# A change to a kernel

A Trainium2 kernel in raw Bass. Each change is traced through the code before it is run; then its result is given, and at the end why.

## The inputs

From the reference program:

~~~python
kernel_name = 'mk_decoder_preln_d1_seqx_r8_1f55f2'
~~~

The reference program's inputs, by name, type and shape:

~~~text
x: float32 [4, 256, 256]
ctx_512: float32 [4, 1601, 64]
L0_attn_wq: float32 [2048, 256]
L0_attn_wk: float32 [512, 256]
L0_attn_wv: float32 [512, 256]
L0_attn_wo: float32 [256, 2048]
L0_xattn_Wq: float32 [256, 256]
L0_xattn_Wkv_expand: float32 [512, 64]
L0_xattn_Wout: float32 [256, 256]
L0_ffn_w_gate: float32 [256, 1024]
L0_ffn_w_up: float32 [256, 1024]
L0_ffn_w_down: float32 [1024, 256]
~~~

## The kernel

This version passes the check below. Parts that the changes do not touch are left out, as marked.

~~~python
from contextlib import ExitStack
import numpy as np
import concourse.bass as bass
from concourse import mybir
ALU = mybir.AluOpType
ACT = mybir.ActivationFunctionType
AX = mybir.AxisListType
F32 = mybir.dt.float32
BF16 = mybir.dt.bfloat16
P = 128
B, S, D = 4, 256, 256
KT = D // P
TT = S // P
H, KV, HD = 32, 8, 64
R = H // KV
HALF = HD // 2
WIN = 32
QB = 32
NQB = S // QB
WK = QB + WIN
PAIRS = KV // 2
GROUPS = KV // 4
QG = GROUPS * R
RG = QG + GROUPS
XH, XD, L = 16, 16, 64
HG = XH * XD // P
HPT = P // XD
XU0, XU1 = 4, 8
XU = XU0 + XU1
UNITS = NQB + XU
FF = 1024
# ... lines 32 to 56 stand in the diff
    batches, m = divmod(n, RG)
    return batches * (4 * GROUPS + 2 * QG) + (4 * m if m <= GROUPS else 4 * GROUPS + 2 * (m - GROUPS))
def build(nc, x, ctxT, wqk, wv, wo, xwq, xwk, xwv, xwo, wgu, wd, trig, masks, ident, rowmask, out):
    es = ExitStack()
    with es:
        def sb(name, shape, dt=F32):
            return es.enter_context(nc.sbuf_tensor(name, shape, dt))
        def sem(name):
            return es.enter_context(nc.semaphore(name))
        wqk_sb = sb("wqk_sb", [P, KT, RG, 2, P])
        wv_sb = sb("wv_sb", [P, KT, KV * HD])
        wo_sb = sb("wo_sb", [P, PAIRS, R, D])
        xwq_sb = sb("xwq_sb", [P, KT, D])
        xwk_sb = sb("xwk_sb", [L, D])
        xwv_sb = sb("xwv_sb", [L, D])
# ... lines 72 to 88 stand in the diff
        rstd = sb("rstd", [P, 3, TT])
        xn = sb("xn", [P, 3, TT, D])
        xnT = sb("xnT", [P, 3, KT, S])
        rope = sb("rope", [P, 2, 2, 2, S])
# ... lines 93 to 96 left out
        prob = sb("prob", [P, ND, 512])
        mx = sb("mx", [P, ND, 8])
        total = sb("total", [P, ND, 8])
        inv = sb("inv", [P, ND, 8])
        pT = sb("pT", [P, 2, 512])
        ctx_sb = sb("ctx_sb", [L, S])
        k2T = sb("k2T", [P, HG, S])
        k2d = sb("k2d", [P, HG, HPT, S])
        v2z = sb("v2z", [P, TT, XH, 2 * XD])
# ... lines 106 to 118 stand in the diff
        s_wo, s_xw, s_wgu, s_wd = s_wrest
        s_xln = sem("s_xln")
        s_xres = sem("s_xres")
        s_ctx = sem("s_ctx")
        s_zero = sem("s_zero")
        s_cbf = sem("s_cbf")
        s_filled = [sem(f"s_filled{k}") for k in range(NM)]
        s_drained = [sem(f"s_drained{k}") for k in range(NM)]
        s_stats = sem("s_stats")
        s_mom = sem("s_mom")
        s_var = sem("s_var")
        s_rstd = sem("s_rstd")
        s_xn = sem("s_xn")
        s_addP = sem("s_addP")
        s_addV = sem("s_addV")
        s_score = sem("s_score")
        s_max = sem("s_max")
        s_sub = sem("s_sub")
        s_exp = sem("s_exp")
        s_sum = sem("s_sum")
        s_inv = sem("s_inv")
        s_norm = sem("s_norm")
        s_tr = sem("s_tr")
        s_pT = sem("s_pT")
# ... lines 143 to 149 stand in the diff
        s_part = sem("s_part")
        s_wins = sem("s_wins")
        s_kept = sem("s_kept")
        s_out = sem("s_out")
# ... lines 154 to 156 left out
        def half_banks(name, b):
            return bank(name, b).rearrange("p (t n) -> p t n", t=2)
        def wait_filled(eng, name, b):
            k, n = ring_use(name, b)
            eng.wait_ge(s_filled[k], n + 1)
        def wait_drained(eng, name, b):
            k, n = ring_use(name, b)
            eng.wait_ge(s_drained[k], n + 1)
        def wait_before(eng, name, b):
            wait_drained(eng, name, b - 1 if not isinstance(b, int) or b else None)
        def filled(name, b):
            return s_filled[ring_use(name, b)[0]]
        def drained(name, b):
            return s_drained[ring_use(name, b)[0]]
        block = es.enter_context(nc.Block())
        @block.sync
        def _(sp):
# ... lines 174 to 192 stand in the diff
            sp.dma_start(wgu_sb[:], wgu).then_inc(s_wgu, 16)
            sp.dma_start(wd_sb[:], wd).then_inc(s_wd, 16)
            for b in range(B):
# ... lines 196 to 207 stand in the diff
            def claim(name, b):
                k, n = ring_use(name, b)
                if not (isinstance(n, int) and n == 0):
                    pe.wait_ge(s_drained[k], n)
            def transpose_norm(name, b, which, n):
                claim(name, b)
                pe.wait_ge(s_xn, n)
                o = half_banks(name, b)
                for k in range(KT):
                    for t in range(TT):
                        mm = pe.transpose(o[:, k, t * P:(t + 1) * P], xn[:, which, t, k * P:(k + 1) * P],
                                          ident_sb[:])
                mm.then_inc(filled(name, b), 1)
            def rope_group(name, b, g):
                claim(name, b)
                o = half_banks(name, b)
                for half in range(2):
                    for k in range(KT):
                        mm = pe.matmul(o[:, half, :], wqk_sb[:, k, g, half, :], xnT[:, 0, k, :],
                                       start=(k == 0), stop=(k == KT - 1))
                mm.then_inc(filled(name, b), 1)
            def v_tile(name, b, t):
                claim(name, b)
                for k in range(KT):
                    mm = pe.matmul(bank(name, b), xnT[:, 0, k, t * P:(t + 1) * P], wv_sb[:, k, :],
                                   start=(k == 0), stop=(k == KT - 1))
                mm.then_inc(filled(name, b), 1)
# ... lines 235 to 248 stand in the diff
                                       skip_group_check=True)
# ... lines 250 to 263 stand in the diff
                                   start=False, stop=True, skip_group_check=True)
                mm.then_inc(s_score, 1)
            def unit_transpose(b, i):
                u = UNITS * b + i
                pe.wait_ge(s_norm, u + 1)
# ... lines 269 to 273 left out
                mm.then_inc(s_tr, 1)
            def unit_values(b, i):
# ... lines 276 to 278 left out
                if i < NQB:
                    if i == 0:
                        wait_before(pe, "v0", b)
                        wait_before(pe, "v1", b)
                        if not (isinstance(b, int) and b == 0):
                            pe.wait_ge(s_o2T, b)
                    else:
                        pe.wait_ge(s_oT, NQB * b + i)
                    for p in range(PAIRS):
                        mm = pe.matmul(ps[:, BANK_O, p * P:(p + 1) * P], vb[:, i, p, :], pT_i[:, p, :],
                                       start=True, stop=True)
# ... lines 290 to 296 stand in the diff
                    for pair in range(2 - tile):
                        quad = (h0 + 2 * pair) % HPT // 2
                        o = ps[32 * quad:32 * quad + 32, BANK_O, :].rearrange("p (g s) -> p g s", g=HG)
# ... lines 300 to 308 left out
            def window_out(b, t):
                if t == 0:
                    claim("wo", b)
                pe.wait_ge(s_oT, NQB * b + NQB // TT * (t + 1))
                n = 0
                for p in range(PAIRS):
                    for r in range(R):
                        mm = pe.matmul(half_banks("wo", b)[:, t, :], qs[:, p, t * P:(t + 1) * P, r],
                                       wo_sb[:, p, r, :], start=(n == 0), stop=(n == H // 2 - 1))
                        n += 1
                if t == TT - 1:
# ... lines 320 to 343 stand in the diff
                for t in range(TT):
                    for g in range(HG):
                        mm = pe.matmul(half_banks("out", b)[:, t, :], o2T[:, g, t * P:(t + 1) * P],
                                       xwo_sb[:, g, :], start=(g == 0), stop=(g == HG - 1))
                mm.then_inc(filled("out", b), 1)
            def gate_up(b, c, j):
                for w, name in enumerate(("gate", "up")):
                    use = f"{name}{c}{j}"
                    claim(use, b)
                    for m in range(2):
                        for k in range(KT):
                            mm = pe.matmul(half_banks(use, b)[:, m, :], wgu_sb[:, k, w, c * 4 + 2 * j + m, :],
                                           xnT[:, 2, k, :], start=(k == 0), stop=(k == KT - 1))
                    mm.then_inc(filled(use, b), 1)
# ... lines 358 to 366 stand in the diff
                if c == FC - 1:
                    mm.then_inc(filled("down", b), 1)
            def batch(b, more):
# ... lines 370 to 429 stand in the diff
            pe.wait_ge(s_xw, 16 * 4)
            pe.wait_ge(s_wgu, 16)
            pe.wait_ge(s_wd, 16)
            for b in range(B):
                batch(b, b + 1 < B)
        @block.vector
        def _(dve):
            def layer_norm(src, which, n):
                for t in range(TT):
                    ins = dve.bn_stats(stats[:, which, t, :], src[:, t, :])
                ins.then_inc(s_stats, 1)
                dve.wait_ge(s_stats, n)
                for t in range(TT):
                    ins = dve.bn_aggr(moments[:, which, t, :], stats[:, which, t, :])
                ins.then_inc(s_mom, 1)
                dve.wait_ge(s_mom, n)
                dve.tensor_scalar(vareps[:, which, :], moments[:, which, :, 1], EPS, None,
                                  ALU.add).then_inc(s_var, 1)
                dve.wait_ge(s_rstd, n)
                for t in range(TT):
                    ins = dve.tensor_scalar(xn[:, which, t, :], src[:, t, :], moments[:, which, t, 0:1],
                                            rstd[:, which, t:t + 1], ALU.subtract, ALU.mult)
                ins.then_inc(s_xn, 1)
            def rope_group(name, b, g, n):
                wait_filled(dve, name, b)
                if n > 2:
                    dve.wait_ge(s_addP, pool_sums(n - 2))
                src = half_banks(name, b)
# ... lines 458 to 464 stand in the diff
                ring = (n - 1) % 2
                cos, sin = rope[:, ring, 0], rope[:, ring, 1]
                if g < QG:
                    G, r = g // R, g % R
                    for up in range(2):
                        rows = slice(64 * up, 64 * up + 64)
                        ins = dve.tensor_tensor(qs[64:128, 2 * G + up, :, r], cos[rows, 1, :], sin[rows, 0, :],
                                                ALU.add)
                else:
                    G = g - QG
                    for i in range(4):
                        rows = slice(32 * i, 32 * i + 32)
                        to = 64 + 32 * (i % 2)
                        ins = dve.tensor_tensor(kd[to:to + 32, 2 * G + i // 2, i % 2, WIN:], cos[rows, 1, :],
                                                sin[rows, 0, :], ALU.add)
                ins.then_inc(s_addV, 1)
            def unit_shape(i):
                return dict(g=8 if i < NQB else (4 if i - NQB < XU0 else 2))
            def unit_max(b, i):
                u = UNITS * b + i
# ... lines 485 to 490 stand in the diff
                    dve.wait_ge(s_tr, u - ND + 1)
                dve.tensor_tensor(prob[:, i % ND, :].rearrange("p (g k) -> p g k", g=g), src,
                                  mx[:, i % ND, 0:g].unsqueeze(2).broadcast_to([P, g, 512 // g]),
                                  ALU.subtract).then_inc(s_sub, 1)
            def unit_sum(b, i):
# ... lines 496 to 507 stand in the diff
                h = hidden[:, c, 2 * j:2 * j + 2, :]
                dve.tensor_tensor(h, h, half_banks(f"up{c}{j}", b), ALU.mult)\
                   .then_inc(drained(f"up{c}{j}", b), 1)
            def sparsify(b, c):
# ... lines 512 to 521 left out
                dve.tensor_tensor(part[:, 3, :], b13, b03, ALU.add).then_inc(s_part, 1)
                dve.wait_ge(s_part, n)
                dve.tensor_tensor(wins[:, 0, :], part[:, 0, :], b01, ALU.add)
                dve.tensor_tensor(wins[:, 1, :], part[:, 1, :], b01, ALU.subtract)
                dve.tensor_tensor(wins[:, 2, :], b23, part[:, 2, :], ALU.subtract)
                dve.tensor_tensor(wins[:, 3, :], part[:, 3, :], b23, ALU.add).then_inc(s_wins, 1)
# ... lines 528 to 599 stand in the diff
        def _(pool):
            def inverse_root(which, n):
                pool.wait_ge(s_var, n)
                pool.tensor_tensor(rstd[:, which, :], vareps[:, which, :], power[:], ALU.pow).then_inc(s_rstd, 1)
            def rope_sums(name, b, g, n):
                wait_drained(pool, name, b)
                ring = (n - 1) % 2
                cos, sin = rope[:, ring, 0], rope[:, ring, 1]
                done = pool_sums(n - 1)
                if g < QG:
                    G, r = g // R, g % R
                    for up in range(2):
                        if done + up:
# ... lines 613 to 619 stand in the diff
                        if done + i:
                            pool.wait_ge(s_addP, done + i)
# ... lines 622 to 628 stand in the diff
                pool.wait_ge(s_inv, u + 1)
# ... lines 630 to 674 stand in the diff
        def _(act):
            def copy_norm(name, b, which):
                wait_filled(act, name, b)
                act.activation(xnT[:, which], half_banks(name, b), ACT.Copy)\
                   .then_inc(drained(name, b), 1)
            def v_blocks(name, b, t):
                wait_filled(act, name, b)
                src = bank(name, b).rearrange("p (c e d) -> p c e d", c=PAIRS, e=2)
                for q in range(P // QB):
                    u = P // QB * t + q
                    for e in range(2):
                        for own in range(2):
                            if u + 1 - own >= NQB:
                                continue
                            to = 64 * e + WIN * own
                            ins = act.activation(vb[to:to + QB, u + 1 - own, :, e * HD:(e + 1) * HD],
                                                 src[q * QB:(q + 1) * QB, :, e, :], ACT.Copy)
# ... lines 692 to 700 stand in the diff
                if not (isinstance(b, int) and u < 2):
                    act.wait_ge(s_av, u - 1)
                act.activation(pT[:, i % 2, :], ps[:, BANK_PT + i % 2, :], ACT.Copy).then_inc(s_pT, 1)
            def unit_out(b, i):
                act.wait_ge(s_av, UNITS * b + i + 1)
# ... lines 706 to 744 stand in the diff
                    if i >= LAG_T:
                        unit_pT(b, NQB + i - LAG_T)
                act.wait_ge(s_av, UNITS * (b + 1))
# ... lines 748 to 750 left out
                for c in range(FC):
                    for j in range(2):
                        use = f"gate{c}{j}"
                        wait_filled(act, use, b)
                        if not (isinstance(b, int) and b == 0):
                            wait_filled(act, "down", b - 1)
                        act.activation(hidden[:, c, 2 * j:2 * j + 2, :], half_banks(use, b), ACT.Silu)\
                   .then_inc(drained(use, b), 1)
                    wait_drained(act, f"up{c}1", b)
# ... lines 760 to 786 stand in the diff
           L0_xattn_Wout, L0_ffn_w_gate, L0_ffn_w_up, L0_ffn_w_down):
    import concourse.bacc as bacc
    from concourse.bass_utils import run_bass_kernel_spmd
# ... lines 790 to 794 left out
    trig, masks, ident, rowmask = constants()
# ... lines 796 to 818 left out
~~~

## The check

Each version is built for the chip and then run in the instruction-level simulator with its race detector on. The run must end, and the outputs must be finite and agree with the reference within bounds. A version can fail by a data race, a semaphore race, a deadlock, NaN or inf, wrong values, a read of memory that it has not written, or a refusal by the build. The simulator fills memory that was never written with NaN and refuses most reads of bytes that still belong to an earlier tile.

## Change 1, to the kernel above

~~~diff
--- before.py
+++ after.py
@@ -32,25 +32,24 @@
 FC = FF // (4 * P)
 EPS = 1e-5
 MASKED = -1.0e37
-LAG_T, LAG_V = 2, 3
+LAG_T, LAG_V = 3, 4
 ND = 4
+X_FILL = {1: 2, 12: 3, 13: 4}
 BANK_S, BANK_PT, BANK_O, BANK_M = 0, 2, 4, 5
 NM = 3
-FIRST_USES = ["ln1", "k0", "k1", "v0", "v1"] + [f"q{g}" for g in range(QG)]
-USES = (["ln1", "k2", "v2", "wo", "k0", "k1", "v0", "ln2", "v1", "q2", "q0", "q1", "q2n",
-         "out", "q3", "q4", "q5", "ln3", "q6", "q7"]
+NEXT_USES = ["ln1", "k0", "k1", "v0", "v1"] + [f"q{g}" for g in range(QG)]
+USES = (["xk", "xv", "ln1", "k0", "wo", "k1", "v0", "v1", "q0", "ln2", "xq", "q1", "q2", "q3", "q4",
+         "out", "q5", "q6", "ln3"]
         + [f"{w}{c}{j}" for c in range(FC) for j in range(2) for w in ("gate", "up")]
-        + ["down"])
-QNAME = ["q0", "q1", "q2n", "q3", "q4", "q5", "q6", "q7"]
-FIRST_USES = ["ln1", "k0", "k1", "v0", "v1"] + QNAME
-LAST_USES = [u for u in USES if u not in FIRST_USES]
+        + ["q7", "down"])
+LAST_USES = [u for u in USES if u not in NEXT_USES]
 def ring_use(name, b):
     if b is None:
-        n = FIRST_USES.index(name)
+        n = NEXT_USES.index(name)
         return n % NM, n // NM
     last = isinstance(b, int) and b == B - 1
     n = (LAST_USES if last else USES).index(name)
-    before = len([m for m in range(len(FIRST_USES)) if m % NM == n % NM])
+    before = len([m for m in range(len(NEXT_USES)) if m % NM == n % NM])
     per = len([m for m in range(len(USES)) if m % NM == n % NM])
     return n % NM, b * per + (before + n // NM)
 def pool_sums(n):
@@ -72,17 +71,15 @@
         xwo_sb = sb("xwo_sb", [P, HG, D])
         wgu_sb = sb("wgu_sb", [P, KT, 2, FC * 4, P])
         wd_sb = sb("wd_sb", [P, FC * 4, D])
-        trig_sb = sb("trig_sb", [P, 3, S])
-        mask_sb = sb("mask_sb", [P, 4, 512], BF16)
+        trig_sb = sb("trig_sb", [P, 2, S])
+        mask_sb = sb("mask_sb", [P, 2 * WK + P], BF16)
+        mask_f = sb("mask_f", [P, 2 * WK + P])
         ident_sb = sb("ident_sb", [P, P])
         ident_bf = sb("ident_bf", [P, P], BF16)
         rowmask_sb = sb("rowmask_sb", [P, HPT])
         power = sb("power", [P, TT])
         x_ln = sb("x_ln", [P, TT, D])
         x_res = sb("x_res", [P, TT, D])
-        x1 = sb("x1", [P, TT, D])
-        x2 = sb("x2", [P, TT, D])
-        y = sb("y", [P, TT, D])
         stats = sb("stats", [P, 3, TT, 6])
         moments = sb("moments", [P, 3, TT, 2])
         vareps = sb("vareps", [P, 3, TT])
@@ -106,13 +103,14 @@
         q2T = sb("q2T", [P, HG, S])
         o2T = sb("o2T", [P, HG, S])
         hidden = sb("hidden", [P, FC, 4, S])
-        mask_f = hidden[:].rearrange("p c j s -> p (c j s)").rearrange("p (m n) -> p m n", m=4)
         mag = sb("mag", [P, 4, S])
         beats = sb("beats", [P, 6, S], BF16)
         part = sb("part", [P, 4, S], BF16)
         wins = sb("wins", [P, 4, S], BF16)
         ps = es.enter_context(nc.psum_tensor("ps", [P, 8, 512], F32))
-        s_const = sem("s_const")
+        s_ident = sem("s_ident")
+        s_trig = sem("s_trig")
+        s_masks = sem("s_masks")
         s_wqk = sem("s_wqk")
         s_wv = sem("s_wv")
         s_wrest = [sem(f"s_w{n}") for n in ("wo", "xattn", "gu", "d")]
@@ -143,7 +141,7 @@
         s_av = sem("s_av")
         s_oT = sem("s_oT")
         s_k2a = sem("s_k2a")
-        s_k2p = sem("s_k2p")
+        s_k2v = sem("s_k2v")
         s_o2T = sem("s_o2T")
         s_mag = sem("s_mag")
         s_beats = sem("s_beats")
@@ -174,19 +172,19 @@
             def load_x(b):
                 return x[b].rearrange("(t p) d -> p t d", p=P)
             sp.dma_start(x_ln[:], load_x(0)).then_inc(s_xln, 16)
-            sp.dma_start(ident_sb[:], ident).then_inc(s_const, 16)
+            sp.dma_start(ident_sb[:], ident).then_inc(s_ident, 16)
             for g in (QG, QG + 1):
                 sp.dma_start(wqk_sb[:, :, g], wqk[:, :, g]).then_inc(s_wqk, 16)
-            sp.dma_start(trig_sb[:], trig).then_inc(s_const, 16)
+            sp.dma_start(trig_sb[:], trig).then_inc(s_trig, 16)
             sp.dma_start(wv_sb[:], wv).then_inc(s_wv, 16)
-            for g in range(0, QG, 4):
-                sp.dma_start(wqk_sb[:, :, g:g + 4], wqk[:, :, g:g + 4]).then_inc(s_wqk, 16)
-            sp.dma_start(mask_f, masks).then_inc(s_const, 16)
-            sp.dma_start(rowmask_sb[:], rowmask).then_inc(s_const, 16)
-            sp.dma_start(x_res[:], load_x(0)).then_inc(s_xres, 16)
-            sp.dma_start(ctx_sb[:], ctxT[0]).then_inc(s_ctx, 16)
+            for g in range(0, QG, 2):
+                sp.dma_start(wqk_sb[:, :, g:g + 2], wqk[:, :, g:g + 2]).then_inc(s_wqk, 16)
+            sp.dma_start(mask_f[:], masks).then_inc(s_masks, 16)
+            sp.dma_start(rowmask_sb[:], rowmask).then_inc(s_masks, 16)
             sp.dma_start(xwk_sb[:], xwk).then_inc(s_xw, 16)
             sp.dma_start(xwv_sb[:], xwv).then_inc(s_xw, 16)
+            sp.dma_start(ctx_sb[:], ctxT[0]).then_inc(s_ctx, 16)
+            sp.dma_start(x_res[:], load_x(0)).then_inc(s_xres, 16)
             sp.dma_start(wo_sb[:], wo).then_inc(s_wo, 16)
             sp.dma_start(xwq_sb[:], xwq).then_inc(s_xw, 16)
             sp.dma_start(xwo_sb[:], xwo).then_inc(s_xw, 16)
@@ -196,12 +194,13 @@
                 if b + 1 < B:
                     sp.wait_ge(s_xn, 3 * b - 1 if b else 1)
                     sp.dma_start(x_ln[:], load_x(b + 1)).then_inc(s_xln, 16)
-                    wait_drained(sp, "wo", b)
-                    sp.dma_start(x_res[:], load_x(b + 1)).then_inc(s_xres, 16)
-                    wait_filled(sp, "v2", b)
+                    wait_filled(sp, "xv", b)
                     sp.dma_start(ctx_sb[:], ctxT[b + 1]).then_inc(s_ctx, 16)
                 wait_drained(sp, "down", b)
-                sp.dma_start(out[b].rearrange("(t p) d -> p t d", p=P), y[:]).then_inc(s_out, 16)
+                sp.dma_start(out[b].rearrange("(t p) d -> p t d", p=P), x_res[:]).then_inc(s_out, 16)
+                if b + 1 < B:
+                    sp.wait_ge(s_out, 16 * (b + 1))
+                    sp.dma_start(x_res[:], load_x(b + 1)).then_inc(s_xres, 16)
             sp.wait_ge(s_out, 16 * B)
         @block.tensor
         def _(pe):
@@ -235,14 +234,20 @@
             def unit_scores(b, i):
                 u = UNITS * b + i
                 if not (isinstance(b, int) and u < 2):
-                    pe.wait_ge(s_sub, u - 1)
+                    if i < 2:
+                        pe.wait_ge(s_exp, u - 1)
+                    elif i < NQB + 2:
+                        pe.wait_ge(s_sub, NQB * b + i - 1)
+                    else:
+                        pe.wait_ge(s_exp, u - 1)
                 o = ps[:, BANK_S + i % 2, :]
                 if i < NQB:
                     if i == 0:
                         pe.wait_ge(s_addP, pool_sums(RG) * (b + 1))
                         pe.wait_ge(s_addV, RG * (b + 1))
-                    pe.matmul(o, ident_bf[:], mask_sb[:, 0 if i == 0 else 1, :], start=True, stop=False,
-                              skip_group_check=True)
+                    at = 0 if i == 0 else WK
+                    pe.matmul(o, ident_bf[:], mask_sb[:, at:at + WK].unsqueeze(1).broadcast_to([P, KV, WK]),
+                              start=True, stop=False, skip_group_check=True)
                     for p in range(PAIRS):
                         mm = pe.matmul(o[:, p * P:(p + 1) * P], qs_rows[:, p, i * P:(i + 1) * P],
                                        kd[:, p, :, i * QB:i * QB + WK], start=False, stop=(p == PAIRS - 1),
@@ -250,14 +255,15 @@
                 else:
                     j = i - NQB
                     if j == 0:
-                        wait_drained(pe, "q2", b)
+                        wait_drained(pe, "xq", b)
                         pe.wait_ge(s_k2a, b + 1)
                     if j == XU0 // HG:
-                        pe.wait_ge(s_k2p, b + 1)
+                        pe.wait_ge(s_k2v, b + 1)
                     tile = 0 if j < XU0 else 1
                     n = 4 if tile == 0 else 2
                     h0 = j * 4 if tile == 0 else (j - XU0) * 2
-                    pe.matmul(o, ident_bf[:], mask_sb[:, 2 + tile, :], start=True, stop=False,
+                    pe.matmul(o.rearrange("p (g k) -> p g k", g=n)[:, :, tile * P:(tile + 1) * P], ident_bf[:],
+                              mask_sb[:, 2 * WK:].unsqueeze(1).broadcast_to([P, n, P]), start=True, stop=False,
                               skip_group_check=True)
                     mm = pe.matmul(o, q2T[:, h0 // HPT, tile * P:(tile + 1) * P],
                                    k2d[:, h0 // HPT, h0 % HPT:h0 % HPT + n, 0:(tile + 1) * P],
@@ -290,7 +296,7 @@
                 else:
                     j = i - NQB
                     if j == 0:
-                        wait_drained(pe, "v2", b)
+                        wait_drained(pe, "xv", b)
                         pe.wait_ge(s_oT, NQB * (b + 1))
                     tile = 0 if j < XU0 else 1
                     h0 = j * 4 if tile == 0 else (j - XU0) * 2
@@ -320,24 +326,24 @@
                     mm.then_inc(filled("wo", b), 1)
             def latent_kv(b):
                 pe.wait_ge(s_ctx, 16 * (b + 1))
-                claim("k2", b)
+                claim("xk", b)
                 for g in range(HG):
-                    mm = pe.matmul(half_banks("k2", b)[:, g, :], xwk_sb[:, g * P:(g + 1) * P], ctx_sb[:],
+                    mm = pe.matmul(half_banks("xk", b)[:, g, :], xwk_sb[:, g * P:(g + 1) * P], ctx_sb[:],
                                    start=True, stop=True)
-                mm.then_inc(filled("k2", b), 1)
-                claim("v2", b)
+                mm.then_inc(filled("xk", b), 1)
+                claim("xv", b)
                 for t in range(TT):
-                    mm = pe.matmul(half_banks("v2", b)[:, t, :], ctx_sb[:, t * P:(t + 1) * P], xwv_sb[:],
+                    mm = pe.matmul(half_banks("xv", b)[:, t, :], ctx_sb[:, t * P:(t + 1) * P], xwv_sb[:],
                                    start=True, stop=True)
-                mm.then_inc(filled("v2", b), 1)
+                mm.then_inc(filled("xv", b), 1)
             def cross_q(b):
-                claim("q2", b)
+                claim("xq", b)
                 wait_drained(pe, "ln2", b)
                 for g in range(HG):
                     for k in range(KT):
-                        mm = pe.matmul(half_banks("q2", b)[:, g, :], xwq_sb[:, k, g * P:(g + 1) * P],
+                        mm = pe.matmul(half_banks("xq", b)[:, g, :], xwq_sb[:, k, g * P:(g + 1) * P],
                                        xnT[:, 1, k, :], start=(k == 0), stop=(k == KT - 1))
-                mm.then_inc(filled("q2", b), 1)
+                mm.then_inc(filled("xq", b), 1)
             def cross_out(b):
                 claim("out", b)
                 pe.wait_ge(s_o2T, b + 1)
@@ -358,9 +364,9 @@
             def down(b, c):
                 if c == 0:
                     claim("down", b)
-                pe.wait_ge(s_kept, FC * b + c + 1)
-                for t in range(TT):
-                    for j in range(4):
+                for j in range(4):
+                    pe.wait_ge(s_kept, 4 * (FC * b + c) + j + 1)
+                    for t in range(TT):
                         mm = pe.matmul(half_banks("down", b)[:, t, :], hidden[:, c, j, t * P:(t + 1) * P],
                                        wd_sb[:, c * 4 + j, :], start=(c == 0 and t == 0 and j == 0),
                                        stop=(c == FC - 1 and j == 3), skip_group_check=True)
@@ -370,60 +376,65 @@
                 for i in range(NQB + LAG_V):
                     if i < NQB:
                         unit_scores(b, i)
-                    if i == 3 and more:
-                        transpose_norm("ln1", b, 0, 3 * (b + 1) + 1 - 2)
-                    if i == NQB:
+                    if i == 1:
                         latent_kv(b)
+                    if i == 4 and more:
+                        transpose_norm("ln1", b, 0, 3 * b + 2)
                     if LAG_T <= i < NQB + LAG_T:
                         unit_transpose(b, i - LAG_T)
-                    if i == NQB + 2:
+                    if i == 8 and more:
+                        wait_drained(pe, "ln1", b)
+                        rope_group("k0", b, QG)
+                    if i == 9:
                         window_out(b, 0)
+                    if i == 10 and more:
+                        rope_group("k1", b, QG + 1)
+                    if i == 11 and more:
+                        v_tile("v0", b, 0)
                     if i >= LAG_V:
                         unit_values(b, i - LAG_V)
                 window_out(b, 1)
                 if more:
-                    wait_drained(pe, "ln1", b)
-                    rope_group("k0", b, QG)
-                    rope_group("k1", b, QG + 1)
-                    v_tile("v0", b, 0)
+                    v_tile("v1", b, 1)
+                    rope_group("q0", b, 0)
                 transpose_norm("ln2", b, 1, 3 * b + (3 if more else 2))
-                if more:
-                    v_tile("v1", b, 1)
                 cross_q(b)
+                if more:
+                    rope_group("q1", b, 1)
                 for i in range(XU + LAG_V):
                     if i < XU:
                         unit_scores(b, NQB + i)
-                    if i >= XU and more:
-                        rope_group(QNAME[i - XU], b, i - XU)
                     if LAG_T <= i < XU + LAG_T:
                         unit_transpose(b, NQB + i - LAG_T)
+                    if i in X_FILL and more:
+                        rope_group(f"q{X_FILL[i]}", b, X_FILL[i])
                     if i >= LAG_V:
                         unit_values(b, NQB + i - LAG_V)
                 cross_out(b)
                 if more:
-                    for g in range(3, 6):
-                        rope_group(QNAME[g], b, g)
+                    rope_group("q5", b, 5)
+                    rope_group("q6", b, 6)
                 transpose_norm("ln3", b, 2, 3 * b + (4 if more else 3))
-                if more:
-                    for g in range(6, QG):
-                        rope_group(QNAME[g], b, g)
                 wait_drained(pe, "ln3", b)
                 for c in range(FC):
                     for j in range(2):
                         gate_up(b, c, j)
+                if more:
+                    rope_group("q7", b, 7)
                 for c in range(FC):
                     down(b, c)
-            pe.wait_ge(s_const, 16 * 4)
+            pe.wait_ge(s_ident, 16)
             transpose_norm("ln1", None, 0, 1)
             wait_drained(pe, "ln1", None)
-            pe.wait_ge(s_wqk, 16 * (GROUPS + 2))
+            pe.wait_ge(s_wqk, 16 * GROUPS)
             rope_group("k0", None, QG)
             rope_group("k1", None, QG + 1)
             pe.wait_ge(s_wv, 16)
             v_tile("v0", None, 0)
             v_tile("v1", None, 1)
+            pe.wait_ge(s_wqk, 16 * (GROUPS + QG // 2))
             for g in range(QG):
-                rope_group(QNAME[g], None, g)
+                rope_group(f"q{g}", None, g)
             pe.wait_ge(s_cbf, 2)
             pe.wait_ge(s_zero, 3)
             pe.wait_ge(s_wo, 16)
@@ -458,7 +469,7 @@
                 ring = (n - 1) % 2
                 cos, sin = rope[:, ring, 0], rope[:, ring, 1]
                 dve.tensor_tensor(cos, src, trig_sb[:, 0:1, :].broadcast_to([P, 2, S]), ALU.mult)
-                dve.tensor_tensor(sin, src, trig_sb[:, 1:3, :], ALU.mult)\
+                dve.tensor_tensor(sin, src, trig_sb[:, 1:2, :].broadcast_to([P, 2, S]), ALU.mult)\
                    .then_inc(drained(name, b), 1)
             def rope_sums(name, b, g, n):
                 wait_drained(dve, name, b)
@@ -485,6 +496,9 @@
                 g = unit_shape(i)["g"]
                 src = ps[:, BANK_S + i % 2, :].rearrange("p (g k) -> p g k", g=g)
                 dve.wait_ge(s_score, u + 1)
+                if i >= NQB:
+                    dve.tensor_reduce(mx[:, i % ND, 0:g], src, AX.X, ALU.max, negate=True).then_inc(s_max, 1)
+                    return
                 dve.tensor_reduce(mx[:, i % ND, 0:g], src, AX.X, ALU.max).then_inc(s_max, 1)
                 dve.wait_ge(s_max, u + 1)
                 if not (isinstance(b, int) and u < ND):
@@ -496,12 +510,19 @@
                 u = UNITS * b + i
                 g = unit_shape(i)["g"]
                 dve.wait_ge(s_exp, u + 1)
-                dve.tensor_reduce(total[:, i % ND, 0:g], prob[:, i % ND, :].rearrange("p (g k) -> p g k", g=g),
-                                  AX.X, ALU.add).then_inc(s_sum, 1)
-                dve.wait_ge(s_sum, u + 1)
+                if i < NQB:
+                    dve.tensor_reduce(total[:, i % ND, 0:g],
+                                      prob[:, i % ND, :].rearrange("p (g k) -> p g k", g=g),
+                                      AX.X, ALU.add).then_inc(s_sum, 1)
+                    dve.wait_ge(s_sum, NQB * b + i + 1)
                 if not (isinstance(b, int) and u < ND):
                     dve.wait_ge(s_norm, u - ND + 1)
                 dve.reciprocal(inv[:, i % ND, 0:g], total[:, i % ND, 0:g]).then_inc(s_inv, 1)
+            def cross_keys(b):
+                wait_drained(dve, "xk", b)
+                for h in range(HPT):
+                    ins = dve.tensor_scalar(k2d[:, 1, h, :], k2T[:, 1, :], rowmask_sb[:, h:h + 1], None, ALU.mult)
+                ins.then_inc(s_k2v, 1)
             def chunk_values(b, c, j):
                 wait_filled(dve, f"up{c}{j}", b)
                 wait_drained(dve, f"gate{c}{j}", b)
@@ -528,72 +549,78 @@
                 dve.wait_ge(s_wins, n)
                 for j, (op, least) in enumerate(((ALU.is_ge, 2.0), (ALU.is_ge, 1.0), (ALU.is_ge, 0.0),
                                                  (ALU.is_le, 1.0))):
-                    ins = dve.scalar_tensor_tensor(hidden[:, c, j, :], wins[:, j, :], least, hidden[:, c, j, :],
-                                                   op, ALU.mult)
-                ins.then_inc(s_kept, 1)
+                    dve.scalar_tensor_tensor(hidden[:, c, j, :], wins[:, j, :], least, hidden[:, c, j, :],
+                                             op, ALU.mult).then_inc(s_kept, 1)
             def add_out(b):
                 wait_filled(dve, "down", b)
-                if not (isinstance(b, int) and b == 0):
-                    dve.wait_ge(s_out, 16 * b)
-                dve.tensor_tensor(y[:], half_banks("down", b), x2[:], ALU.add)\
+                dve.tensor_tensor(x_res[:], half_banks("down", b), x_res[:], ALU.add)\
                    .then_inc(drained("down", b), 1)
+            def next_group(name, b, g, k):
+                n = RG * (b + 1) + k
+                rope_group(name, b, g, n)
+                rope_sums(name, b, g, n)
             def batch(b, more):
-                for i in range(NQB + 1):
+                for i in range(NQB + LAG_V):
                     if i < NQB:
                         unit_max(b, i)
-                    if i >= 1:
+                    if 1 <= i <= NQB:
                         unit_sum(b, i - 1)
                     if i == 1 and more:
                         dve.wait_ge(s_xln, 16 * (b + 2))
                         layer_norm(x_ln, 0, 3 * b + 2)
+                    if i == 5:
+                        cross_keys(b)
+                    if i == 9 and more:
+                        next_group("k0", b, QG, 1)
+                    if i == 10 and more:
+                        next_group("k1", b, QG + 1, 2)
                 wait_filled(dve, "wo", b)
                 dve.wait_ge(s_xres, 16 * (b + 1))
-                dve.tensor_tensor(x1[:], half_banks("wo", b), x_res[:], ALU.add)\
+                dve.tensor_tensor(x_res[:], half_banks("wo", b), x_res[:], ALU.add)\
                    .then_inc(drained("wo", b), 1)
                 wait_drained(dve, "wo", b)
-                layer_norm(x1, 1, 3 * b + (3 if more else 2))
-                n = RG * (b + 1)
-                if more:
-                    for g in range(GROUPS):
-                        rope_group(f"k{g}", b, QG + g, n + g + 1)
-                        rope_sums(f"k{g}", b, QG + g, n + g + 1)
-                for i in range(XU + 1):
+                layer_norm(x_res, 1, 3 * b + (3 if more else 2))
+                if more:
+                    next_group("q0", b, 0, 3)
+                    next_group("q1", b, 1, 4)
+                for i in range(XU + LAG_V):
                     if i < XU:
                         unit_max(b, NQB + i)
-                    if i >= 1:
+                    if 1 <= i <= XU:
                         unit_sum(b, NQB + i - 1)
-                if more:
-                    for g in range(3):
-                        rope_group(QNAME[g], b, g, n + GROUPS + g + 1)
-                        rope_sums(QNAME[g], b, g, n + GROUPS + g + 1)
+                    if i in X_FILL and more:
+                        next_group(f"q{X_FILL[i]}", b, X_FILL[i], 3 + X_FILL[i])
                 wait_filled(dve, "out", b)
-                dve.tensor_tensor(x2[:], half_banks("out", b), x1[:], ALU.add)\
+                dve.tensor_tensor(x_res[:], half_banks("out", b), x_res[:], ALU.add)\
                    .then_inc(drained("out", b), 1)
                 wait_drained(dve, "out", b)
-                layer_norm(x2, 2, 3 * b + (4 if more else 3))
-                if more:
-                    for g in range(3, QG):
-                        rope_group(QNAME[g], b, g, n + GROUPS + g + 1)
-                        rope_sums(QNAME[g], b, g, n + GROUPS + g + 1)
+                layer_norm(x_res, 2, 3 * b + (4 if more else 3))
+                if more:
+                    next_group("q5", b, 5, 8)
+                    next_group("q6", b, 6, 9)
                 for c in range(FC):
                     for j in range(2):
                         chunk_values(b, c, j)
                     sparsify(b, c)
+                if more:
+                    next_group("q7", b, 7, 10)
                 add_out(b)
             dve.memset(power[:], -0.5).then_inc(s_zero, 1)
             dve.wait_ge(s_xln, 16)
             layer_norm(x_ln, 0, 1)
             dve.memset(v2z[:], 0.0).then_inc(s_zero, 1)
-            dve.wait_ge(s_const, 16 * 4)
+            dve.wait_ge(s_ident, 16)
             dve.tensor_copy(ident_bf[:], ident_sb[:]).then_inc(s_cbf, 1)
             dve.wait_ge(s_zero, 3)
+            dve.wait_ge(s_trig, 16)
             for g in range(GROUPS):
                 rope_group(f"k{g}", None, QG + g, g + 1)
                 rope_sums(f"k{g}", None, QG + g, g + 1)
-            dve.tensor_copy(mask_sb[:], mask_f).then_inc(s_cbf, 1)
             for g in range(QG):
-                rope_group(QNAME[g], None, g, GROUPS + g + 1)
-                rope_sums(QNAME[g], None, g, GROUPS + g + 1)
+                rope_group(f"q{g}", None, g, GROUPS + g + 1)
+                rope_sums(f"q{g}", None, g, GROUPS + g + 1)
+            dve.wait_ge(s_masks, 32)
+            dve.tensor_copy(mask_sb[:], mask_f[:]).then_inc(s_cbf, 1)
             for b in range(B):
                 batch(b, b + 1 < B)
         @block.gpsimd
@@ -613,7 +640,7 @@
                             pool.wait_ge(s_addP, done + up)
                         rows = slice(64 * up, 64 * up + 64)
                         pool.tensor_tensor(qs[0:64, 2 * G + up, :, r], cos[rows, 0, :], sin[rows, 1, :],
-                                           ALU.add).then_inc(s_addP, 1)
+                                           ALU.subtract).then_inc(s_addP, 1)
                 else:
                     G = g - QG
                     for i in range(4):
@@ -622,7 +649,7 @@
                         rows = slice(32 * i, 32 * i + 32)
                         to = 32 * (i % 2)
                         pool.tensor_tensor(kd[to:to + 32, 2 * G + i // 2, i % 2, WIN:], cos[rows, 0, :],
-                                           sin[rows, 1, :], ALU.add).then_inc(s_addP, 1)
+                                           sin[rows, 1, :], ALU.subtract).then_inc(s_addP, 1)
             def unit_norm(b, i):
                 u = UNITS * b + i
                 g = 8 if i < NQB else (4 if i - NQB < XU0 else 2)
@@ -630,45 +657,49 @@
                 p = prob[:, i % ND, :].rearrange("p (g k) -> p g k", g=g)
                 pool.tensor_tensor(p, p, inv[:, i % ND, 0:g].unsqueeze(2).broadcast_to([P, g, 512 // g]),
                                    ALU.mult).then_inc(s_norm, 1)
+            def next_group(name, b, g, k):
+                rope_sums(name, b, g, RG * (b + 1) + k)
+            def after_sums(b, k):
+                pool.wait_ge(s_addP, pool_sums(RG) * (b + 1) + pool_sums(k))
             def batch(b, more):
-                pool.wait_ge(s_addP, pool_sums(RG) * (b + 1))
+                after_sums(b, 0)
                 for i in range(NQB):
                     if i == 1 and more:
                         inverse_root(0, 3 * b + 2)
                     unit_norm(b, i)
+                if more:
+                    pool.wait_ge(s_norm, UNITS * b + NQB)
+                    next_group("k0", b, QG, 1)
+                    next_group("k1", b, QG + 1, 2)
+                    after_sums(b, 2)
                 inverse_root(1, 3 * b + (3 if more else 2))
-                wait_drained(pool, "k2", b)
-                for h in range(HPT):
-                    ins = pool.tensor_scalar(k2d[:, 1, h, :], k2T[:, 1, :], rowmask_sb[:, h:h + 1], None, ALU.mult)
-                ins.then_inc(s_k2p, 1)
-                n = RG * (b + 1)
-                if more:
-                    pool.wait_ge(s_k2p, b + 1)
-                    for g in range(GROUPS):
-                        rope_sums(f"k{g}", b, QG + g, n + g + 1)
-                    pool.wait_ge(s_addP, pool_sums(RG) * (b + 1) + pool_sums(GROUPS))
-                for i in range(XU):
-                    unit_norm(b, NQB + i)
-                if more:
-                    pool.wait_ge(s_norm, UNITS * (b + 1))
-                    for g in range(3):
-                        rope_sums(QNAME[g], b, g, n + GROUPS + g + 1)
-                    pool.wait_ge(s_addP, pool_sums(RG) * (b + 1) + pool_sums(GROUPS + 3))
+                if more:
+                    pool.wait_ge(s_rstd, 3 * b + 3)
+                    next_group("q0", b, 0, 3)
+                    next_group("q1", b, 1, 4)
+                    after_sums(b, 4)
+                for i in range(XU + LAG_V):
+                    if 1 <= i <= XU:
+                        unit_norm(b, NQB + i - 1)
+                    if i in X_FILL and more:
+                        pool.wait_ge(s_norm, UNITS * b + NQB + min(i, XU))
+                        g = X_FILL[i]
+                        next_group(f"q{g}", b, g, 3 + g)
+                        after_sums(b, 3 + g)
                 inverse_root(2, 3 * b + (4 if more else 3))
                 if more:
                     pool.wait_ge(s_rstd, 3 * b + 4)
-                    for g in range(3, QG):
-                        rope_sums(QNAME[g], b, g, n + GROUPS + g + 1)
+                    for g in range(5, QG):
+                        next_group(f"q{g}", b, g, 3 + g)
             pool.wait_ge(s_zero, 1)
             inverse_root(0, 1)
             pool.memset(kd[:], 0.0)
             pool.memset(vb[:], 0.0).then_inc(s_zero, 1)
             pool.wait_ge(s_zero, 3)
-            pool.wait_ge(s_const, 16 * 4)
             for g in range(GROUPS):
                 rope_sums(f"k{g}", None, QG + g, g + 1)
             for g in range(QG):
-                rope_sums(QNAME[g], None, g, GROUPS + g + 1)
+                rope_sums(f"q{g}", None, g, GROUPS + g + 1)
             for b in range(B):
                 batch(b, b + 1 < B)
         @block.scalar
@@ -692,9 +723,20 @@
                 ins.then_inc(drained(name, b), 1)
             def unit_exp(b, i):
                 u = UNITS * b + i
-                act.wait_ge(s_sub, u + 1)
-                p = prob[:, i % ND, :]
-                act.activation(p, p, ACT.Exp, scale=float((HD if i < NQB else XD) ** -0.5)).then_inc(s_exp, 1)
+                if i < NQB:
+                    act.wait_ge(s_sub, NQB * b + i + 1)
+                    act.activation(prob[:, i % ND, :], prob[:, i % ND, :], ACT.Exp, scale=HD ** -0.5)\
+                       .then_inc(s_exp, 1)
+                    return
+                act.wait_ge(s_max, u + 1)
+                act.wait_ge(s_tr, u - ND + 1)
+                g = 4 if i - NQB < XU0 else 2
+                k = 512 // g
+                for h in range(g):
+                    ins = act.activation(prob[:, i % ND, h * k:(h + 1) * k],
+                                         ps[:, BANK_S + i % 2, h * k:(h + 1) * k], ACT.Exp,
+                                         bias=mx[:, i % ND, h:h + 1], accum_out=total[:, i % ND, h:h + 1])
+                ins.then_inc(s_exp, 1)
             def unit_pT(b, i):
                 u = UNITS * b + i
                 act.wait_ge(s_tr, u + 1)
@@ -706,39 +748,42 @@
                 act.activation(qs_rows[:, :, i * P:(i + 1) * P],
                                ps[:, BANK_O, :].rearrange("p (c n) -> p c n", c=PAIRS), ACT.Copy).then_inc(s_oT, 1)
             def latent_kv(b):
-                wait_filled(act, "k2", b)
-                act.activation(k2T[:], half_banks("k2", b), ACT.Copy)\
-                   .then_inc(drained("k2", b), 1)
-                wait_filled(act, "v2", b)
-                src = half_banks("v2", b).rearrange("p t (h e d) -> p t h e d", h=XH // 2, e=2)
+                wait_filled(act, "xk", b)
+                act.activation(k2T[:], half_banks("xk", b), ACT.Copy)\
+                   .then_inc(drained("xk", b), 1)
+                wait_filled(act, "xv", b)
+                src = half_banks("xv", b).rearrange("p t (h e d) -> p t h e d", h=XH // 2, e=2)
                 for e in range(2):
                     for t in range(TT):
                         ins = act.activation(v2z[:, t, e::2, e * XD:(e + 1) * XD], src[:, t, :, e, :], ACT.Copy)
-                ins.then_inc(drained("v2", b), 1)
+                ins.then_inc(drained("xv", b), 1)
+            def cross_keys(b, h):
+                if h == 0:
+                    wait_drained(act, "xk", b)
+                ins = act.activation(k2d[:, 0, h, :], k2T[:, 0, :], ACT.Copy, scale=rowmask_sb[:, h:h + 1])
+                if h == HPT - 1:
+                    ins.then_inc(s_k2a, 1)
             def batch(b, more):
                 for i in range(NQB + LAG_V):
                     if i < NQB:
                         unit_exp(b, i)
-                    if i == 3 and more:
+                    if i == 2:
+                        latent_kv(b)
+                    if i == 4 and more:
                         copy_norm("ln1", b, 0)
                     if LAG_T <= i < NQB + LAG_T:
                         unit_pT(b, i - LAG_T)
                     if i >= LAG_V:
                         unit_out(b, i - LAG_V)
-                    if i == NQB:
-                        latent_kv(b)
-                wait_drained(act, "k2", b)
-                for h in range(HPT):
-                    ins = act.activation(k2d[:, 0, h, :], k2T[:, 0, :], ACT.Copy, scale=rowmask_sb[:, h:h + 1])
-                ins.then_inc(s_k2a, 1)
+                    if 3 <= i < 3 + HPT:
+                        cross_keys(b, i - 3)
                 if more:
                     v_blocks("v0", b, 0)
+                    v_blocks("v1", b, 1)
                 copy_norm("ln2", b, 1)
-                if more:
-                    v_blocks("v1", b, 1)
-                wait_filled(act, "q2", b)
-                act.activation(q2T[:], half_banks("q2", b), ACT.Copy)\
-                   .then_inc(drained("q2", b), 1)
+                wait_filled(act, "xq", b)
+                act.activation(q2T[:], half_banks("xq", b), ACT.Copy, scale=XD ** -0.5)\
+                   .then_inc(drained("xq", b), 1)
                 for i in range(XU + LAG_T):
                     if i < XU:
                         unit_exp(b, NQB + i)
@@ -760,27 +805,24 @@
                     if c or not (isinstance(b, int) and b == 0):
                         act.wait_ge(s_beats, FC * b + c)
                     act.activation(mag[:], hidden[:, c], ACT.Abs).then_inc(s_mag, 1)
-            act.wait_ge(s_const, 16 * 4)
             copy_norm("ln1", None, 0)
             act.wait_ge(s_zero, 3)
             v_blocks("v0", None, 0)
             v_blocks("v1", None, 1)
+            act.wait_ge(s_masks, 32)
             for b in range(B):
                 batch(b, b + 1 < B)
 def constants():
     inv_freq = (1.0 / np.float32(10000.0) ** (np.arange(0, HD, 2, dtype=np.float32) / np.float32(HD)))
     angle = np.arange(S, dtype=np.float32)[:, None] * inv_freq.astype(np.float32)[None, :]
     cos, sin = np.cos(angle).T, np.sin(angle).T
-    trig = np.tile(np.stack([cos, sin, -sin], axis=1), (4, 1, 1)).astype(np.float32)
+    trig = np.tile(np.stack([cos, sin], axis=1), (4, 1, 1)).astype(np.float32)
     q, k = np.arange(QB)[:, None], np.arange(WK)[None, :]
     hidden = (k > WIN + q) | (k < q)
     first = hidden | (k < WIN)
-    masks = np.zeros((P, 4, 512), np.float32)
-    masks[:, 0] = np.tile(np.repeat(np.where(first, MASKED, 0.0), R, 0), (1, KV))
-    masks[:, 1] = np.tile(np.repeat(np.where(hidden, MASKED, 0.0), R, 0), (1, KV))
-    later = np.where(np.arange(P)[None, :] > np.arange(P)[:, None], MASKED, 0.0)
-    masks[:, 2] = np.tile(later, (1, 4))
-    masks[:, 3] = np.tile(np.concatenate([np.zeros((P, P)), later], 1), (1, 2))
+    later = np.arange(P)[None, :] > np.arange(P)[:, None]
+    masks = np.concatenate([np.repeat(first, R, 0), np.repeat(hidden, R, 0), later], axis=1)
+    masks = np.where(masks, MASKED, 0.0).astype(np.float32)
     rowmask = (np.arange(P)[:, None] // XD == np.arange(HPT)[None, :]).astype(np.float32)
     return trig, masks, np.eye(P, dtype=np.float32), rowmask
 def kernel(x, ctx_512, L0_attn_wq, L0_attn_wk, L0_attn_wv, L0_attn_wo, L0_xattn_Wq, L0_xattn_Wkv_expand,
~~~

### Trace

1. The hunks in order.
 - Constants: `LAG_T, LAG_V = 3, 4`, new `X_FILL`, a reordered `USES`, `NEXT_USES`; the PSUM ring of three banks is renumbered.
 - Buffers: `trig_sb` has 2 planes, `mask_sb` 256 columns, `mask_f` is its own tensor; `x1`, `x2`, `y` go.
 - Semaphores: `s_const` becomes `s_ident`, `s_trig`, `s_masks`; `s_k2p` becomes `s_k2v`.
 - SP: wqk query groups load in four DMAs of two; `x_res` is reloaded after the output.
 - PE: score waits, broadcast masks, xk/xv/xq names, per-slice `s_kept`, new issue order, an early `s_wqk` wait.
 - DVE: negated cross max, no cross subtract, `cross_keys`, in-place `x_res`, `next_group`.
 - Pool: subtract in the rope sums, new group placement.
 - ACT: cross exp from PSUM with `accum_out`, scale moved to the xq copy, `cross_keys`.
 - Host: trig and masks rebuilt.

2. Ring order for a middle batch. PE issues xk, xv (i=1), ln1 (4), k0 (8), wo (claimed at 9), k1 (10), v0 (11), v1, q0, ln2, xq, q1, q2 (cross i=1), q3 (12), q4 (13), out, q5, q6, ln3, eight gate/up, q7, down. That is `USES` entry for entry, 29 names. The last batch keeps xk, xv, wo, ln2, xq, out, ln3, gates, down, which is `LAST_USES`. Do the claims cycle? v1 (index 7, bank 1) needs wo drained, and DVE adds wo after k0 and k1, both issued earlier. q7 (27, bank 0) needs up10, drained before DVE reaches q7; down (28, bank 1) needs gate11. No cycle shows.

3. Score banks. The cross units no longer increment `s_sub`, so its count is 8 per batch. For i=2 in batch 1, PE waits `NQB * b + i - 1` = 9, which is the subtract of self unit 0. For i=9 it waits 16, the subtract of unit 7. For i=10, u=30, `s_exp` 29 is the exp of unit 28. For i=0 of batch 1, u=20, `s_exp` 19 covers unit 18. Every bank's last reader is covered, since cross exp follows `s_max`.

4. Softmax slots. Can cross exp overwrite a `prob` or `total` slot in use? `act.wait_ge(s_tr, u - ND + 1)` means unit u-4 was transposed, hence normalised, hence its reciprocal read `total`. `mx` at unit u is written after `unit_sum` of u-2, which waited on that unit's exp. `s_sum` is awaited at `NQB * b + i + 1`, matching self-only increments. The bias is minus the max and q2T already carries 1/4, so exp(s - max) has the same scaling as before.

5. Masks. Self: 8 broadcasts of 64 columns make 512. Cross tile 1: n=2, 256 columns written at 128..255 and 384..511 with `start=True`. Does the next matmul corrupt the other columns? The Trainium skill's PSUM page says the first matmul clears the bits of the whole bank, and a later one overwrites where a bit is clear. So unmasked columns are overwritten and masked ones accumulate. The host array is 64 + 64 + 128 = 256 wide and agrees.

6. Rope. Both halves now multiply +sin, and Pool computes cos half 0 minus sin half 1, the old sum with -sin. k0..q7 have n = 1..10, and `rope_group` waits for Pool's sums of n-2. kd is rewritten only after DVE saw all self scores; qs only after wo is filled, which ends both `window_out` calls.

7. Pool and DVE in the cross loop. At i=1 Pool normalises unit 0, then takes q2; DVE takes q2 after sum 0; PE issues q2 after scores 1 without needing the norm of unit 0. At i=12 PE transposes unit 9 before q3, and Pool has normed it. Both advance.

8. Residual. `x_res` takes wo, out and down in place; SP sends it after down is drained, waits `s_out` at 16(b+1), then reloads. DVE's next use waits `s_xres`. The cross keys: k2T is awaited through xk drained, and ACT reaches the next xk only after `s_av` of the whole batch, so k2d and v2z readers are finished.

9. Startup DMAs. SP issues, with no wait between:
 - `for g in (QG, QG + 1):` two DMAs, each `.then_inc(s_wqk, 16)`;
 - trig, wv;
 - `for g in range(0, QG, 2):` four DMAs, each `.then_inc(s_wqk, 16)`.
 Total 6 × 16 = 96. PE now does `pe.wait_ge(s_wqk, 16 * GROUPS)`, that is 32, then reads groups 8 and 9, and later waits 16 × (2 + 4) = 96. The old code had 2 + 2 DMAs and waited only for 64, the complete total. Does 32 mean the first two landed? The Trainium skill's DMA page says a DMA's increments come one by one from engines that finish independently, that completion is not FIFO per issuing queue, and that DMAs in flight sharing one semaphore can let a threshold pass early. Increments of the q-group DMAs can therefore make up 32 while a piece of group 8 or 9 is missing. Is there another order? SP waits on nothing between these issues, and PE's earlier waits are `s_ident`, `s_xn` and the ln1 drain, none tied to `s_wqk`. The suspicion stands.

10. Do the other DMA waits share this? `s_masks` is awaited at 32 of 32, `s_ident` and `s_trig` at 16 of 16, `s_xw` at 64 of 64. The next `s_xln` load follows `s_xn`, the next `s_ctx` load follows xv filled, and `s_out` is awaited in SP itself. Only `s_wqk` has a partial threshold.

11. Weighing. Ring, softmax, masks and residual close on printed lines; the DRAM declarations in the left-out tail cannot be checked. The partial wait on `s_wqk` exists on every schedule as a wait that different increments can meet, at the very start. The read of `wqk_sb` before its bytes land is the consequence, but the wait itself comes first. The forecast is a semaphore race.

Verdict before the run: it fails with a semaphore race (chance of passing: 21 in 100).

### Result

The version failed with a semaphore race.

~~~text
SemaphoreRace: PE (I-110) waits for semaphore $103 s_wqk >= 32, which can be met by SP (I-54) (incremented it to 16), SP (I-55) (incremented it to 32) and also by SP (I-60) (incremented it to 80), SP (I-61) (incremented it to 96): on hardware the wait may pass after either.
~~~

## Trying a fix

Step 9 found this fault: its partial wait for 32 is the message's `s_wqk >= 32`. I-54 and I-55, reaching 16 and 32, are the loads of groups 8 and 9; I-60 and I-61, reaching 80 and 96, are the last two query-group loads. The query groups need a semaphore of their own.

~~~diff
--- before.py
+++ after.py
@@ -113,4 +113,5 @@
         s_masks = sem("s_masks")
         s_wqk = sem("s_wqk")
+        s_wqk_q = sem("s_wqk_q")
         s_wv = sem("s_wv")
         s_wrest = [sem(f"s_w{n}") for n in ("wo", "xattn", "gu", "d")]
@@ -179,5 +180,5 @@
             sp.dma_start(wv_sb[:], wv).then_inc(s_wv, 16)
             for g in range(0, QG, 2):
-                sp.dma_start(wqk_sb[:, :, g:g + 2], wqk[:, :, g:g + 2]).then_inc(s_wqk, 16)
+                sp.dma_start(wqk_sb[:, :, g:g + 2], wqk[:, :, g:g + 2]).then_inc(s_wqk_q, 16)
             sp.dma_start(mask_f[:], masks).then_inc(s_masks, 16)
             sp.dma_start(rowmask_sb[:], rowmask).then_inc(s_masks, 16)
@@ -433,5 +434,5 @@
             v_tile("v0", None, 0)
             v_tile("v1", None, 1)
-            pe.wait_ge(s_wqk, 16 * (GROUPS + QG // 2))
+            pe.wait_ge(s_wqk_q, 16 * (QG // 2))
             for g in range(QG):
                 rope_group(f"q{g}", None, g)
~~~

`s_wqk` now ends at 32, the total of its two DMAs, and `s_wqk_q` at 64, the total of its four, so both waits need every increment. The early start on k0 and k1 stays. One more semaphore is used and no wait is added, so no new cycle arises. The race showed at startup, so a fault in the reordered batches or the in-place `x_res` may still be hidden; the traced orders hold, which favours a pass. Chance of passing: 77 in 100.

The patched version passed the check.

The run confirms that both waits now count totals, 32 of `s_wqk` and 64 of `s_wqk_q`, and that nothing hidden behind the first fault fails the check; the patched version was not run on a chip. The patch cures the fault: it adds no order, costs one semaphore, and k0 and k1 still need not wait for the query weights. The printed lines show no other partial threshold on startup DMAs.

## Why change 1 failed

The deciding rule is in the Trainium skill's DMA page: DMAs complete independently, and increments of a later one in flight on the same semaphore can fill an earlier threshold. Where a wait counts DMA increments, an increment outside the count is safe only if it is ordered after the wait or after the increments counted; the query loads were ordered after neither. Before the change the wait took the full total. A chip could be harmed too: that page reports stale reads on trn2 from this sharing, so PE could multiply weights not yet landed (not run).

The trace in hindsight. The forecast before the first run was right, and step 9 decided it: 2 + 4 DMAs give 96, PE waits for 32, and SP issues them without a wait between. The old code had 2 + 2 DMAs and waited for 64.

Recounted: 29 names in `USES`; down at index 28, bank 1; `s_sub` thresholds 9 and 16 for i=2 and i=9 of batch 1; mask width 64 + 64 + 128 = 256. The result settles the doubt over `s_wqk`. The patched version keeps the new ring, softmax and residual code and passes, so the check raises nothing against steps 2 to 8; for the chip that settles nothing. Step 11 names the DRAM declarations as left out; the finding does not rest on them.

To carry over. When a wait takes only a first part of the DMAs on a semaphore, compare the threshold with the total of all increments that can be in flight on it. A partial count does not name which transfers landed, unless the increments outside the count are ordered after the wait or after the increments counted.
